# A change to a kernel

A Trainium2 kernel in raw Bass. Each change is traced through the code before it is run; then its result is given, and at the end why.

## The inputs

From the reference program:

~~~python
kernel_name = 'mk_recurrent_d2_jaxref_r8_55c615'
~~~

The reference program's inputs, by name, type and shape:

~~~text
L0_attn_x: float32 [1, 2048, 128]
L0_attn_w_dw: float32 [128, 3]
L0_attn_w_pw: float32 [128, 128]
L0_attn_w_qkv: float32 [384, 128]
L0_attn_w_o: float32 [128, 128]
L0_attn_w_gate: float32 [128, 128]
L0_attn_b_gate: float32 [128]
L0_attn_ln_g: float32 [128]
L0_attn_ln_b: float32 [128]
L0_attn_w_moe_gate: float32 [4, 128]
L0_attn_w1: float32 [4, 512, 128]
L0_attn_b1: float32 [4, 512]
L0_attn_w2: float32 [4, 128, 512]
L0_attn_b2: float32 [4, 128]
L0_ffn_Wg: float32 [128, 16]
L0_ffn_W1: float32 [16, 128, 256]
L0_ffn_b1: float32 [16, 256]
L0_ffn_W2: float32 [16, 256, 128]
L0_ffn_b2: float32 [16, 128]
L1_attn_qkv: float32 [128, 3, 16, 64]
L1_attn_q_bias: float32 [16, 64]
L1_attn_positional: float32 [32, 16, 64]
L1_attn_out_kernel: float32 [1024, 128]
L1_attn_out_bias: float32 [128]
L1_ffn_W_r: float32 [128, 128]
L1_ffn_W_k: float32 [128, 128]
L1_ffn_W_v: float32 [128, 128]
L1_ffn_mu_r: float32 [128]
L1_ffn_mu_k: float32 [128]
~~~

## The kernel

This version passes the check below. Parts that the changes do not touch are left out, as marked.

~~~python
from contextlib import ExitStack
import numpy as np
import concourse.bass as bass
from concourse import mybir
F32 = mybir.dt.float32
BF16 = mybir.dt.bfloat16
F16 = mybir.dt.float16
ACT = mybir.ActivationFunctionType
ALU = mybir.AluOpType
AX_X = mybir.AxisListType.X
AX_XY = mybir.AxisListType.XY
P = 128
T = 2048
D = 128
NT = T // P
CW = 512
NC = T // CW
# ... lines 18 to 104 left out
def layernorm(dve, step, s_ln, s_sqrt, tok, stats, mv, vare, std, rstd, newt):
# ... lines 106 to 111 left out
    dve.tensor_scalar(vare[:], mv[:, :, 1], EPS, None, ALU.add).then_inc(s_ln, 1)
    dve.wait_ge(s_sqrt, 1)
    step(dve.reciprocal(rstd[:], std[:]))
    step(dve.tensor_tensor(newt[:], rstd[:], rstd[:], ALU.mult))
    step(dve.tensor_tensor(newt[:], newt[:], vare[:], ALU.mult))
# ... lines 117 to 120 left out
def mixer0(nc, dram, keep, t0):
# ... lines 122 to 124 left out
    with ExitStack() as ctx:
# ... lines 126 to 130 left out
        vare, std, newt, nmr = (sb(n + "0", [P, NT]) for n in ("vare", "std", "newt", "nmr"))
# ... lines 132 to 161 left out
        s_ln, s_sqrt, s_norm = sem("ln_var0"), sem("ln_sqrt0"), sem("ln_ready0")
# ... lines 163 to 241 left out
        def _(pe):
# ... lines 243 to 267 left out
            def spin(k, times):
                begin(k)
                for _ in range(times):
                    pe.matmul(bank(k)[:], sel[:, 0, :], sel[:, 0:TPC, :].rearrange("p m d -> p (m d)"), start=True, stop=True)
            def finish(c, m):
                if m == 4:
                    if c == NC - 1:
                        spin(("R", c), 2)
# ... lines 276 to 281 left out
                elif m == 6:
                    if c == NC - 1:
                        spin(("O", c), 1)
# ... lines 285 to 342 left out
            def beat(u, c, m, coming, going):
                if u == SC * (NC - 1):
                    spin(("R", NC - 2), 2)
# ... lines 346 to 365 left out
            spin(("O", NC - 1), 3)
        @block.scalar
        def _(act):
# ... lines 369 to 410 left out
            def roots(k):
                r = slice(2 * TPC * k, 2 * TPC * (k + 1))
                act.wait_ge(s_ln, k + 1)
                act.activation(std[:, r], vare[:, r], ACT.Sqrt).then_inc(s_sqrt, 1)
# ... lines 415 to 431 left out
            def beat(u, c, m, coming, going):
# ... lines 433 to 448 left out
                elif HALVES_AT <= u < HALVES_AT + 2 * NC:
                    at = span((u - HALVES_AT) // 2)
                    if u % 2 == HALVES_AT % 2:
                        act.wait_ge(s_ln, 3)
                        act.activation(w1_high[:, at], w1_all[:, at], ACT.Copy, scale=scales[:, 0:1])
                    else:
                        act.activation(w1_all[:, at], w1_all[:, at], ACT.Copy, scale=scales[:, 0:1]).then_inc(s_sqrt, 1)
                elif u == UNITS + 5:
                    act.wait_ge(s_ln, 4)
                    act.activation(std[:, 0:EARLY], vare[:, 0:EARLY], ACT.Sqrt).then_inc(s_sqrt, 1)
            at_beats(beat)
        @block.gpsimd
        def _(pool):
# ... lines 462 to 490 left out
            def beat(u, c, m, coming, going):
# ... lines 492 to 498 left out
                if u == BOUND_AT + 2:
                    pool.wait_ge(s_ln, 3)
# ... lines 501 to 509 left out
        def _(dve):
# ... lines 511 to 582 left out
            def bound_scales():
                dve.wait_ge(s_rl, 1)
                step(dve.tensor_scalar(tops[:, 0:2], BOUND, 1e-30, None, ALU.max))
                dve.reciprocal(scales[:, 0:2], tops[:, 0:2]).then_inc(s_ln, 1)
# ... lines 587 to 589 left out
            def statistics_half(k):
# ... lines 591 to 599 left out
                dve.tensor_scalar(vare[:, r], mv[:, r, 1], EPS, None, ALU.add).then_inc(s_ln, 1)
                dve.wait_ge(s_sqrt, k + 1)
                step(dve.reciprocal(rstd[:, r], std[:, r]))
                step(dve.tensor_tensor(newt[:, r], rstd[:, r], rstd[:, r], ALU.mult))
                step(dve.tensor_tensor(newt[:, r], newt[:, r], vare[:, r], ALU.mult))
# ... lines 605 to 656 left out
            def early_variance():
                dve.tensor_scalar(vare[:, 0:EARLY], mv[:, 0:EARLY, 1], EPS, None, ALU.add).then_inc(s_ln, 1)
            def early_tiles():
                first = slice(0, EARLY)
                dve.wait_ge(s_sqrt, 3 + NC)
                step(dve.reciprocal(rstd[:, first], std[:, first]))
                step(dve.tensor_tensor(newt[:, first], rstd[:, first], rstd[:, first], ALU.mult))
                step(dve.tensor_tensor(newt[:, first], newt[:, first], vare[:, first], ALU.mult))
# ... lines 665 to 671 left out
            def beat(u, c, m, coming, going):
# ... lines 673 to 685 left out
                elif HALVES_AT + 2 <= u < HALVES_AT + 2 + 2 * NC and u % 2 == HALVES_AT % 2:
                    c = (u - HALVES_AT - 2) // 2
                    dve.wait_ge(s_sqrt, 3 + c)
# ... lines 689 to 708 left out
def experts0(nc, dram, keep, t0):
# ... lines 710 to 714 left out
    with ExitStack() as ctx:
# ... lines 716 to 720 left out
        vare, std, newt = (sb(n + "0b", [P, NT]) for n in ("vare", "std", "newt"))
# ... lines 722 to 747 left out
        s_ln, s_sqrt, s_hn = sem("ln_var0b"), sem("ln_sqrt0b"), sem("h_tiles")
# ... lines 749 to 1062 left out
        def _(act):
# ... lines 1064 to 1068 left out
            act.wait_ge(s_ln, 1)
            act.activation(std[:, EARLY:], vare[:, EARLY:], ACT.Sqrt).then_inc(s_sqrt, 1)
# ... lines 1071 to 1101 left out
            for n in range(len(GROUPS)):
# ... lines 1103 to 1114 left out
                elif n == ROUTED_AT + 1:
                    act.wait_ge(s_nsum, 1)
                    act.activation(ncol[:], R[0][:, 0:PAIRS], ACT.Sqrt).then_inc(s_nrt, 1)
# ... lines 1118 to 1127 left out
                elif n == ROUTED_AT + 4:
                    act.wait_ge(s_ln1, 1)
                    act.activation(std[:, 0:EARLY], vare[:, 0:EARLY], ACT.Sqrt).then_inc(s_root1, 1)
# ... lines 1131 to 1133 left out
                    act.activation(top[:], top2[:], ACT.Sqrt).then_inc(s_top, 1)
        @block.vector
        def _(dve):
# ... lines 1137 to 1188 left out
            dve.tensor_scalar(vare[:, late], mv[:, late, 1], EPS, None, ALU.add).then_inc(s_ln, 1)
            h_tiles(TPC, EARLY)
            dve.memset(counts[:], 0.0)
            dve.wait_ge(s_sqrt, 1)
            step(dve.reciprocal(rstd[:, late], std[:, late]))
            step(dve.tensor_tensor(newt[:, late], rstd[:, late], rstd[:, late], ALU.mult))
            step(dve.tensor_tensor(newt[:, late], newt[:, late], vare[:, late], ALU.mult))
# ... lines 1196 to 1303 left out
            def early_variance1():
                first = slice(0, EARLY)
                dve.tensor_scalar(vare[:, first], mv1[:, first, 1], EPS, None, ALU.add).then_inc(s_ln1, 1)
# ... lines 1307 to 1312 left out
            def early_norms1():
                first = slice(0, EARLY)
                dve.wait_ge(s_root1, 1)
                step(dve.reciprocal(rstd1[:, first], std[:, first]))
                step(dve.tensor_tensor(newt[:, first], rstd1[:, first], rstd1[:, first], ALU.mult))
                step(dve.tensor_tensor(newt[:, first], newt[:, first], vare[:, first], ALU.mult))
# ... lines 1319 to 1406 left out
def attention1(nc, dram, keep, out_dram):
# ... lines 1408 to 1413 left out
    with ExitStack() as ctx:
# ... lines 1415 to 1449 left out
        vare, std, newt = (sb(n + "1", [P, TPC]) for n in ("vare", "std", "newt"))
# ... lines 1451 to 1457 left out
        s_v, s_ln, s_sqrt, s_xn = sem("dve_step1"), sem("last_var1"), sem("last_sqrt1"), sem("xn_tiles1")
# ... lines 1459 to 1486 left out
        pro_items = [(kind, 0, c, bank.take()) for c in range(NC) for kind in ("pos", "q", "k")]
# ... lines 1488 to 1490 left out
        pro_all = pro_items + [x for a in sorted(pro_late) for x in pro_late[a] if x[3] is not None]
# ... lines 1492 to 1548 left out
        def _(sp):
# ... lines 1550 to 1579 left out
            def first_rows(c):
                staged([x[3] for x in pro_items if x[2] == c], 0)
# ... lines 1582 to 1708 left out
        def _(pe):
# ... lines 1710 to 1731 left out
                        ins = pe.matmul(out[:, at], xl[:, t], pair_w[:, 3, 0, :], start=False, stop=True)
                elif kind == "maxima":
                    pe.wait_ge(s_max, a_end(c) if ahead(p) else PRO_A + PER_A * p + {0: LEAD - NB, 1: LEAD, 2: LEAD + NB}[rel] + a_end(c))
                    ins = pe.transpose(out[0:TPC, 0:P], negm[:, rel % 2, TPC * c:TPC * (c + 1)], ident[:])
                elif kind == "turn":
                    pe.wait_ge(s_otok, 2 * NC * p + (NC + c + 2 if rel == 0 else 1))
                    for i in range(TPC):
                        ins = pe.transpose(out[:, i * P:(i + 1) * P], otok[:, TPC * c + i, :], ident[:])
                elif kind == "project":
                    _, b2, before2 = count(turn_tok, p)
                    pe.wait_ge(s_free[b2], before2 + 1)
                    w = wo[:, p + 1 + rel, :] if isinstance(p, int) else wo[:, bass.ds(p + (1 + rel), 1), :]
                    for i in range(TPC):
                        ins = pe.matmul(out[:, i * P:(i + 1) * P], oT[:, i * P:(i + 1) * P], w, start=True, stop=True)
                ins.then_inc(s_item, 1)
            def row_scores(h, a, g):
                i, cc = A_TILES[a]
                out = A[g % 2]
                diagonal = cc == i // TPC
                w = (i % TPC + 1) * P if diagonal else CW
                pe.matmul(out[:, 0:w], heads[h][QHI][0:RH, i * P:(i + 1) * P], heads[h][KHI][0:RH, cc * CW:cc * CW + w],
                          start=True, stop=True).then_inc(s_a, 1)
            def scores(h, c, j, n):
                r = max(0, j - TPC * c)
                w = CW - r * P
                out = S[n % 2]
                qh, ql, kh, kl = heads[h]
                q0, q1, k0, k1 = (c + 1) * CW - w, (c + 1) * CW, j * P, (j + 1) * P
                pe.matmul(out[:, 0:w], kh[0:KR, k0:k1], qh[0:KR, q0:q1], start=True, stop=False, skip_group_check=True)
                pe.matmul(out[:, 0:w], kl[0:RH, k0:k1], qh[0:RH, q0:q1], start=False, stop=False, skip_group_check=True)
                pe.matmul(out[:, 0:w], kh[0:RH, k0:k1], ql[0:RH, q0:q1], start=False, stop=True,
                          skip_group_check=True).then_inc(s_st, 1)
            def values(h, c, j, n):
                r = max(0, j - TPC * c)
                halved = n >= ALL - TPC * NC
                high = prob[:, n % PB, :].bitcast(BF16).rearrange("p (q e) -> p q e", e=2)
                for s in range(r, TPC):
                    cs = slice((s - r) * P, (s - r + 1) * P)
                    at = s * (HS + 1)
                    sums = A[0] if halved and s >= HALF else O[c % 2]
                    both, part = sums[:, at:at + HS + 1], sums[:, at:at + HS]
                    pe.matmul(both, high[:, cs, 1], vh[h][:, j, 0:HS + 1], start=(j == 0 and (s == 0 or halved and s == HALF)), stop=False,
                              skip_group_check=True)
                    pe.matmul(part, high[:, cs, 1], vh[h][:, j, HS + 1:VW], start=False, stop=False, skip_group_check=True)
                    ins = pe.matmul(both, plow[:, n % PB, cs], vh[h][:, j, 0:HS + 1], start=False, stop=j == TPC * c + s,
                                    skip_group_check=True)
                ins.then_inc(s_pv, 1)
            def turned_x(c):
                for i in range(TPC):
                    t = TPC * c + i
                    if t >= 2 * TPC:
                        pe.wait_ge(s_xn, t - 2 * TPC + 1)
                    ins = pe.transpose(TURNED[c][:, i * P:(i + 1) * P], early_xn[:, t, :] if c < 2 else xn[:, t, :], ident[:])
                ins.then_inc(s_turn, 1)
            def ffn(kind, c):
                n = ffn_number[(kind, c)]
                out = FFN[n % 4]
                if n == 0:
                    pe.wait_ge(s_pad, 1)
                    pe.wait_ge(s_xT, NC)
                    pe.wait_ge(s_mix, 1)
                if n >= 4:
                    pe.wait_ge(s_ffo, n - 3)
                if kind == "k_sum":
                    pe.matmul(out[:], w_mix[:, 1, 0, :], xT[:, 1 + c * CW:1 + (c + 1) * CW], start=True, stop=False)
                    ins = pe.matmul(out[:], w_mix[:, 1, 1, :], xT[:, c * CW:(c + 1) * CW], start=False, stop=True)
                elif kind == "r_sum":
                    for i in range(TPC):
                        t = c * CW + i * P
                        at = out[:, i * P:(i + 1) * P]
                        pe.matmul(at, xT[:, 1 + t:1 + t + P], w_mix[:, 0, 0, :], start=True, stop=False)
                        ins = pe.matmul(at, xT[:, t:t + P], w_mix[:, 0, 1, :], start=False, stop=True)
                else:
                    pe.wait_ge(s_kact, c + 1)
                    for i in range(TPC):
                        ins = pe.matmul(out[:, i * P:(i + 1) * P], kact[:, c % 2, i * P:(i + 1) * P], ffw[:, 2, :], start=True,
                                        stop=True)
                ins.then_inc(s_ff, 1)
            def spin(times):
                for _ in range(times):
# ... lines 1812 to 1824 stand in the diff
                if i % TPC == 0 and cc == 0:
                    pe.wait_ge(s_move[i // TPC], MOVES)
                if a >= 2:
                    pe.wait_ge(s_max, a - 1)
                row_scores(0, a, a)
                for (kind, rel, c, tok) in pro_late.get(a, ()):
                    if tok is None:
                        ffn(kind, c)
                    else:
                        item(kind, rel, c, tok, -1)
            def score_tile(p, n):
                h, (c, j) = n // NB, B_TILES[n % NB]
                if SLOTS * p + n >= 2:
                    pe.wait_ge(s_exp, SLOTS * p + n - 1)
                elif n == 0:
                    pe.wait_ge(s_ffo, len(ffn_order))
                if j == 0:
                    pe.wait_ge(s_mrow[c], 16 * (2 * p + h + 1))
                scores(h, c, j, n)
            def row_tile(p, n):
                rel, a = A_SLOTS[n]
                if p == PAIRS - 1 and rel == 2:
                    return
                i, cc = A_TILES[a]
                if i % TPC == 0 and cc == 0:
                    pe.wait_ge(s_move[i // TPC], 2 * MOVES * p + {0: MOVES, 1: 2 * MOVES, 2: 3 * MOVES}[rel])
                pe.wait_ge(s_max, PRO_A + PER_A * p + n - 1)
                row_scores(rel % 2, a, PRO_A + n)
            def slot_items(p, n):
                items = plan[p == PAIRS - 1]
                for (kind, rel, c, tok) in items[n]:
                    item(kind, rel, c, tok, p, turn_tok=turn_item(items, rel, c) if kind == "project" else None)
            def value_tile(p, m):
                h, (c, j) = m // NB, B_TILES[m % NB]
                if j == 0:
                    if 2 * NC * p + NC * h + c >= 2:
                        pe.wait_ge(s_otok, 2 * NC * p + NC * h + c)
                    if 2 * NC * p + NC * h + c == 2 * NC * PAIRS - 1:
                        pe.wait_ge(s_max, PRO_A + PER_A * (PAIRS - 1) + LEAD + NB)
                    if c == 0:
                        pe.wait_ge(s_mv[h], 16 * (p + 1))
                pe.wait_ge(s_low, SLOTS * p + m + 1)
                values(h, c, j, SLOTS * p + m)
            for n in range(0, ALL + DRAIN, 2):
                two = (n, n + 1)
                for k in two:
                    if k < ALL:
                        score_tile(*divmod(k, SLOTS))
                        row_tile(*divmod(k, SLOTS))
                        slot_items(*divmod(k, SLOTS))
                for k in two:
                    if k >= DRAIN:
                        value_tile(*divmod(k - DRAIN, SLOTS))
            for k in range(2):
                _, b, used = fin_turn[k]
                pe.wait_ge(s_free[b], used)
                pe.wait_ge(s_otok, 2 * NC * PAIRS + 1 + k)
                for i in range(HALF * k, HALF * (k + 1)):
                    ins = pe.transpose(M[b][:, i * P:(i + 1) * P], otok[:, TPC * (NC - 1) + i, :], ident[:])
                ins.then_inc(s_item, 1)
            for k in range(2):
                pe.wait_ge(s_free[fin_turn[k][1]], fin_turn[k][2] + 1)
                _, b, used = fin_project[k]
                pe.wait_ge(s_free[b], used)
                for i in range(HALF * k, HALF * (k + 1)):
                    ins = pe.matmul(M[b][:, i * P:(i + 1) * P], oT[:, i * P:(i + 1) * P], wo[:, PAIRS, :], start=True, stop=True)
                ins.then_inc(s_item, 1)
        @block.scalar
        def _(act):
            def item(kind, rel, c, tok, p, highs):
                it = max(p, 0) if isinstance(p, int) else p
                done, b, _ = count(tok, it)
                a0, a1 = c * CW, (c + 1) * CW
                if kind in ("pos", "project"):
                    return
                act.wait_ge(s_item, done)
                if kind in ("q", "k"):
                    if not ahead(p) and kind == "q":
                        act.wait_ge(s_move[c], 2 * MOVES * (p + 1))
                    if kind == "q":
                        act.activation(stage[QHI][:, a0:a1], M[b][:], ACT.Identity, bias=bq[:, p + 1:p + 2]).then_inc(s_high, 1)
                    else:
                        act.activation(stage[KHI][:, a0:a1], M[b][:], ACT.Copy).then_inc(s_high, 1)
                elif kind == "v":
                    if not ahead(p) and c == 0:
                        for h in (0, 1):
                            act.wait_ge(s_mv[h], 16 * (p + 1))
                    act.activation(stage_v[:, TPC * c:TPC * (c + 1), :, 0:HS],
                                   M[b][:].rearrange("p (n h d) -> p n h d", n=TPC, h=2), ACT.Copy).then_inc(s_high, 1)
                elif kind == "maxima":
                    if rel > 0:
                        act.wait_ge(s_mrow[c], 16 * (2 * p + rel))
                    act.activation(mrow[:, c, :], M[b][0:TPC, 0:P], ACT.Copy, scale=1.0 / M_UNIT).then_inc(s_free[b], 1)
                elif kind == "turn":
                    act.activation(oT[:], M[b][:], ACT.Copy).then_inc(s_free[b], 1)
            def high_x(c):
                act.wait_ge(s_turn, c + 1)
                act.activation(xh[:, c * CW:(c + 1) * CW], TURNED[c][:], ACT.Copy).then_inc(s_xh, 1)
            def full_x(c):
                act.wait_ge(s_xl, c + 1)
                act.activation(xT[:, 1 + c * CW:1 + (c + 1) * CW], TURNED[c][:], ACT.Copy).then_inc(s_xT, 1)
            def ffn(kind, c):
                n = ffn_number[(kind, c)]
                out = FFN[n % 4]
                act.wait_ge(s_ff, n + 1)
                if kind == "k_sum":
                    if c >= 1:
                        act.wait_ge(s_kact, c)
                    act.activation(krelu[:], out[:], ACT.Relu).then_inc(s_ffo, 1)
                    act.wait_ge(s_ffo, n + 1)
                    if c >= 2:
                        act.wait_ge(s_ff, ffn_number[("kv_sum", c - 2)] + 1)
                    act.activation(kact[:, c % 2, :], krelu[:], ACT.Square).then_inc(s_kact, 1)
                elif kind == "r_sum":
                    if c >= 2:
                        act.wait_ge(s_gate, c - 1)
                    act.activation(rsig[:, c % 2, :], out[:], ACT.Sigmoid).then_inc(s_ffo, 1)
                else:
                    if c >= 2:
                        act.wait_ge(s_gate, c - 1)
                    act.activation(kvs[:, c % 2, :], out[:], ACT.Copy).then_inc(s_ffo, 1)
            def late(a):
                for (kind, rel, c, tok) in pro_late.get(a, ()):
                    if tok is None:
                        ffn(kind, c)
                    else:
                        item(kind, rel, c, tok, -1, 0)
            high_x(0)
# ... lines 1953 to 1964 stand in the diff
                h, (c, j) = n // NB, B_TILES[n % NB]
                k, w = SLOTS * p + n, CW - max(0, j - TPC * c) * P
                act.wait_ge(s_st, k + 1)
                if k >= PB:
                    act.wait_ge(s_pv, k - PB + 1)
                act.activation(prob[:, k % PB, 0:w], S[k % 2][:, 0:w], ACT.Exp,
                               scale=sigma[:, 2 * p + h:2 * p + h + 1]).then_inc(s_exp, 1)
            def scaled(p, m):
                h, (c, j) = m // NB, B_TILES[m % NB]
                if j < TPC * (c + 1) - 1:
                    return
                g = 2 * NC * p + NC * h + c
                if h == 0 and c == 0:
                    act.wait_ge(s_item, count(turn_item(plan[p == PAIRS - 1], -1, 3), p)[0])
                if g == 0:
                    act.wait_ge(s_otok, 1)
                if g == 2 * NC * PAIRS - 1:
                    for k in range(2):
                        act.wait_ge(s_rec, g + 1 + k)
                        scaled_tiles(h, c, (O[c % 2], A[0])[k], HALF * k, HALF * (k + 1))
                        _, b, _ = fin_turn[k]
                        act.wait_ge(s_item, fin_turn[k][0] + 1)
                        at = slice(HALF * k * P, HALF * (k + 1) * P)
                        act.activation(oT[:, at], M[b][:, at], ACT.Copy).then_inc(s_free[b], 1)
                    return
                act.wait_ge(s_rec, g + 1)
                scaled_tiles(h, c, O[c % 2], 0, TPC)
            def scaled_tiles(h, c, sums, s0, s1):
                for s in range(s0, s1):
                    ins = act.activation(otok[:, TPC * c + s, HS * h:HS * (h + 1)],
                                         sums[:, s * (HS + 1):s * (HS + 1) + HS], ACT.Copy,
                                         scale=rsum[:, c % 2, s:s + 1])
                ins.then_inc(s_otok, 1)
            def negated(k):
                if k == 0:
                    act.wait_ge(s_gate, NC)
                at = slice(k % 2 * (CW // 2), (k % 2 + 1) * (CW // 2))
                g = gate[:, TPC * (k // 2):TPC * (k // 2 + 1), :].rearrange("p n d -> p (n d)")
                act.activation(negated_exp[:, k // 2, at], g[:, at], ACT.Exp, scale=-1.0).then_inc(s_silu, 1)
            for n in range(ALL + SCALE):
                if n < ALL:
                    exps(*divmod(n, SLOTS))
                    p, at = divmod(n, SLOTS)
                    for (kind, rel, c, tok) in plan[p == PAIRS - 1][at]:
                        item(kind, rel, c, tok, p, 0)
                    if n in NEGATED:
                        negated(NEGATED[n])
                if n >= SCALE:
                    scaled(*divmod(n - SCALE, SLOTS))
        @block.vector
        def _(dve):
            def item(kind, rel, c, tok, p, high):
                it = max(p, 0) if isinstance(p, int) else p
                done, b, _ = count(tok, it)
                a0, a1 = c * CW, (c + 1) * CW
                if kind in ("maxima", "turn"):
                    return
                dve.wait_ge(s_item, done)
                if kind == "pos":
                    if not ahead(p):
                        dve.wait_ge(s_plow, NC * p + c + 1)
                    ins = dve.scalar_tensor_tensor(turned[:, c, :], M[b][:], bpos[:, p + 1:p + 2], angle[:, a0:a1], ALU.add, ALU.mult)
                elif kind == "project":
                    if p == 0 and rel < 0:
                        dve.wait_ge(s_bias, 16)
                    s = acc[:, TPC * c:TPC * (c + 1), :]
                    ins = dve.tensor_tensor(s, M[b][:].rearrange("p (n d) -> p n d", d=D), s, ALU.add)
                else:
                    dve.wait_ge(s_high, HIGHS * (p + 1) + high + 1)
                    if kind == "q":
                        ins = dve.scalar_tensor_tensor(stage[QLO][:, a0:a1], M[b][:], bq[:, p + 1:p + 2], stage[QHI][:, a0:a1],
                                                       ALU.add, ALU.subtract)
                    elif kind == "k":
                        ins = dve.tensor_tensor(stage[KLO][:, a0:a1], M[b][:], stage[KHI][:, a0:a1], ALU.subtract)
                    elif kind == "v":
                        t = slice(TPC * c, TPC * (c + 1))
                        ins = dve.tensor_tensor(stage_v[:, t, :, HS + 1:VW], M[b][:].rearrange("p (n h d) -> p n h d", n=TPC, h=2),
                                                stage_v[:, t, :, 0:HS], ALU.subtract)
                ins.then_inc(s_free[b], 1)
            def join_pos(c, step, p):
                k = NC * (p + 1) + c
                a0, a1 = c * CW, (c + 1) * CW
                if step == 0:
                    dve.wait_ge(s_shift[c], 16 * (p + 2))
                    dve.tensor_tensor(shifted[:, c, :], turned[0:2 * FREQS, c, :], shifted[:, c, :], ALU.add).then_inc(s_psum, 1)
                elif step == 1:
                    dve.wait_ge(s_move[c], 2 * MOVES * (p + 1))
                    dve.wait_ge(s_psum, k + 1)
                    dve.tensor_copy(stage_pos[:, 0, a0:a1], shifted[:, c, :]).then_inc(s_phigh, 1)
                else:
                    dve.wait_ge(s_phigh, k + 1)
                    dve.tensor_tensor(stage_pos[:, 1, a0:a1], shifted[:, c, :], stage_pos[:, 0, a0:a1], ALU.subtract).then_inc(s_plow, 1)
            def row_max(h, a, g, p, head):
                i, cc = A_TILES[a]
                w = (i % TPC + 1) * P if cc == i // TPC else CW
                dve.wait_ge(s_a, g + 1 + PER_A * p)
                last = cc == i // TPC
                out = negm[:, h, i:i + 1] if last else part[:, i % 2, cc:cc + 1]
                before = 3e38
                if g + PER_A * p >= 2:
                    dve.wait_ge(s_max, g - 1 + PER_A * p)
                if cc > 0:
                    dve.wait_ge(s_max, g + PER_A * p)
                    before = part[:, i % 2, cc - 1:cc]
                if cc == 0 and not last:
                    dve.tensor_reduce(out, A[g % 2][:, 0:w], AX_X, ALU.max, negate=True).then_inc(s_max, 1)
                else:
                    add = mask_rows[:, CW + P - w:CW + P] if last else mask_rows[:, 0:w]
                    dve.tensor_tensor_reduce(junk[:, g % 2, 0:w], A[g % 2][:, 0:w], add, -1.0, before, ALU.add, ALU.min,
                                             out).then_inc(s_max, 1)
            steps = [0]
            def step(ins):
                steps[0] += 1
                ins.then_inc(s_v, 1)
                dve.wait_ge(s_v, steps[0])
            def normal(c):
                for i in range(TPC * c, TPC * (c + 1)):
                    dve.tensor_scalar(xn[:, i, :], x_tok[:, i, :], mv[:, i, 0:1], rstd[:, i:i + 1], ALU.subtract,
                                      ALU.mult).then_inc(s_xn, 1)
            def low_x(c):
                dve.wait_ge(s_xh, c + 1)
                dve.tensor_tensor(xl[:, c * CW:(c + 1) * CW], TURNED[c][:], xh[:, c * CW:(c + 1) * CW],
                                  ALU.subtract).then_inc(s_xl, 1)
            def last_statistics():
                for i in range(EARLY, NT):
                    ins = dve.bn_stats(stats[:, i, :], x_tok[:, i, :])
                step(ins)
                for i in range(EARLY, NT):
                    ins = dve.bn_aggr(mv[:, i, :], stats[:, i, :])
                step(ins)
                dve.tensor_scalar(vare[:], mv[:, EARLY:NT, 1], EPS, None, ALU.add).then_inc(s_ln, 1)
            def last_norms():
                r = rstd[:, EARLY:NT]
                dve.wait_ge(s_sqrt, 1)
                step(dve.reciprocal(r, std[:]))
                step(dve.tensor_tensor(newt[:], r, r, ALU.mult))
                step(dve.tensor_tensor(newt[:], newt[:], vare[:], ALU.mult))
                step(dve.tensor_scalar(newt[:], newt[:], -0.5, 1.5, ALU.mult, ALU.add))
                step(dve.tensor_tensor(r, r, newt[:], ALU.mult))
            highs = [0]
            def first_item(kind, rel, c, tok):
                item(kind, rel, c, tok, -1, highs[0])
# ... lines 2107 to 2127 stand in the diff
                for (kind, rel, c, tok) in pro_late.get(a, ()):
                    if tok is not None:
                        first_item(kind, rel, c, tok)
            high = highs[0]
            def inverted(p, m):
                h, (c, j) = m // NB, B_TILES[m % NB]
                if j == TPC * (c + 1) - 1:
                    dve.wait_ge(s_pv, SLOTS * p + m + 1)
                    sums = O[c % 2][:, 0:TPC * (HS + 1)].rearrange("p (s v) -> p s v", v=HS + 1)[:, :, HS]
                    if SLOTS * p + m == ALL - 1:
                        sums = A[0][:, 0:TPC * (HS + 1)].rearrange("p (s v) -> p s v", v=HS + 1)[:, :, HS]
                        dve.reciprocal(rsum[:, c % 2, HALF:TPC], sums[:, HALF:TPC]).then_inc(s_rec, 1)
                        return
                    dve.reciprocal(rsum[:, c % 2, :], sums).then_inc(s_rec, 1)
                elif SLOTS * p + m == ALL - 3:
                    dve.wait_ge(s_pv, ALL - 2)
                    sums = O[c % 2][:, 0:TPC * (HS + 1)].rearrange("p (s v) -> p s v", v=HS + 1)[:, :, HS]
                    dve.reciprocal(rsum[:, c % 2, 0:HALF], sums[:, 0:HALF]).then_inc(s_rec, 1)
            def flat(x, c):
                return x[:, TPC * c:TPC * (c + 1), :].rearrange("p n d -> p (n d)")
            def opened(c, op, k):
                w = CW // (8 if op == "inverse" else 2)
                at = slice(k * w, (k + 1) * w)
                e, g = negated_exp[:, c, at], flat(gate, c)[:, at]
                dve.wait_ge(s_silu, 2 * c + 2)
                dve.wait_ge(s_v, steps[0])
                if op == "plus":
                    ins = dve.scalar_tensor_tensor(e, e, 1.0, e, ALU.add, ALU.max)
                elif op == "inverse":
                    ins = dve.reciprocal(e, e)
                else:
                    ins = dve.tensor_tensor(g, g, e, ALU.mult)
                ins.then_inc(s_v, 1)
                steps[0] += 1
            fins = [0]
            def finished(ins):
                ins.then_inc(s_fin, 1)
                fins[0] += 1
            def finish(c):
                if fins[0] == 0:
                    dve.wait_ge(s_v, steps[0])
                kind, rel = ("project", -1) if c == NC - 1 else ("project", 0)
                tok = next(x[3] for n in range(SLOTS) for x in plan[True][n] if x[:3] == (kind, rel, c))
                dve.wait_ge(s_free[tok[1]], count(tok, PAIRS - 1)[2] + 1)
                s = flat(acc, c)
                finished(dve.tensor_tensor(s, s, flat(gate, c), ALU.mult))
                dve.wait_ge(s_fin, fins[0])
                finished(dve.tensor_tensor(s, s, flat(x_tok, c), ALU.add))
            def last_half(k):
                at = slice(HALF * k * P, HALF * (k + 1) * P)
                n, b, _ = fin_project[k]
                s, g = flat(acc, NC - 1)[:, at], flat(gate, NC - 1)[:, at]
                dve.wait_ge(s_item, n + 1)
                if k == 0:
                    dve.wait_ge(s_fin, fins[0])
                finished(dve.tensor_tensor(g, M[b][:, at], g, ALU.mult))
                dve.wait_ge(s_fin, fins[0])
                finished(dve.tensor_tensor(s, s, g, ALU.add))
            for n in range(ALL + DRAIN + 2):
                if n < ALL:
                    p, at = divmod(n, SLOTS)
                    last = p == PAIRS - 1
                    rel, a = A_SLOTS[at]
                    if not (last and rel == 2):
                        row_max(rel % 2, a, PRO_A + at, p, 2 * p + rel)
                    high = high if at else 0
                    for (kind, rel, c, tok) in plan[last][at]:
                        item(kind, rel, c, tok, p, high)
                        high += kind in ("q", "k", "v")
                    if at >= JOIN_SLOT and (at - JOIN_SLOT) % 2 == 0 and (at - JOIN_SLOT) // 2 < len(JOINS) and not last:
                        join_pos(*JOINS[(at - JOIN_SLOT) // 2], p)
                    if n in OPENED:
                        opened(*OPENED[n])
                    if last and at in FINISHED:
                        finish(FINISHED[at])
                if n >= DRAIN + 2:
                    inverted(*divmod(n - DRAIN - 2, SLOTS))
            for k in range(2):
                last_half(k)
KEEP_BOTH = [("ident", [P, P], F32), ("ones", [P, P], F32)]
# ... lines 2208 to 2303 left out
~~~

## The check

Each version is built for the chip and then run in the instruction-level simulator with its race detector on. The run must end, and the outputs must be finite and agree with the reference within bounds. A version can fail by a data race, a semaphore race, a deadlock, NaN or inf, wrong values, a read of memory that it has not written, or a refusal by the build. The simulator fills memory that was never written with NaN and refuses most reads of bytes that still belong to an earlier tile. The race detector takes semaphore waits and drains, with what follows from them, as order. Queue order serves between TensorE's matmuls and transposes, except in the row-tile case below; on another engine it does not order a compute instruction's write after an earlier compute instruction's read, whatever the distance. It also counts as data races, when nothing orders them, two engines on one PSUM bank and 32-partition quadrant, reads included; two matmuls from different row tiles of one tiling mode into one bank and quadrant; and two Pool instructions in which different Q7 cores both read or both write the same 16 partitions, the cores being counted from each operand's start partition. A wait on an engine's compute instruction covers its earlier compute instructions. Most reads of SBUF or PSUM bytes last written under another tensor's name are refused, padding included.

## Change 1, to the kernel above

~~~diff
--- before.py
+++ after.py
@@ -1812,13 +1812,14 @@
                     pe.matmul(A[1][:], pair_w[:, 0, 0, :], pair_w[:, 0:2, :, :].rearrange("p k h q -> p (k h q)"), start=True,
                               stop=True)
             turned_x(0)
+            turned_x(1)
             for c in range(NC):
-                if c + 1 < NC:
-                    turned_x(c + 1)
                 if c > 0:
-                    spin(6)
+                    spin(3)
                 for (kind, rel, c2, tok) in pro_items[3 * c:3 * c + 3]:
                     item(kind, rel, c2, tok, -1)
+                if c + 2 < NC:
+                    turned_x(c + 2)
             pe.wait_ge(s_table, 64)
             for a in range(PRO_A):
                 i, cc = A_TILES[a]
@@ -1953,12 +1954,12 @@
             for c in range(NC):
                 if c + 1 < NC:
                     high_x(c + 1)
+                if c == 1:
+                    act.wait_ge(s_ln, 1)
+                    act.activation(std[:], vare[:], ACT.Sqrt).then_inc(s_sqrt, 1)
                 for (kind, rel, c2, tok) in pro_items[3 * c:3 * c + 3]:
                     item(kind, rel, c2, tok, -1, 0)
                 full_x(c)
-                if c == 0:
-                    act.wait_ge(s_ln, 1)
-                    act.activation(std[:], vare[:], ACT.Sqrt).then_inc(s_sqrt, 1)
             for a in range(PRO_A):
                 late(a)
             def exps(p, n):
@@ -2107,21 +2108,22 @@
                 highs[0] += kind in ("q", "k", "v")
             dve.memset(xT[:, 0:1], 0.0).then_inc(s_pad, 1)
             low_x(0)
+            low_x(1)
             first_item(*pro_items[0])
             normal(2)
-            last_statistics()
             for x in pro_items[1:3]:
                 first_item(*x)
-            low_x(1)
-            first_item(*pro_items[3])
+            low_x(2)
+            last_statistics()
+            for x in pro_items[3:6]:
+                first_item(*x)
             last_norms()
             normal(3)
-            for x in pro_items[4:6]:
+            for x in pro_items[6:9]:
                 first_item(*x)
-            for c in range(2, NC):
-                low_x(c)
-                for x in pro_items[3 * c:3 * c + 3]:
-                    first_item(*x)
+            low_x(3)
+            for x in pro_items[9:12]:
+                first_item(*x)
             dve.wait_ge(s_mask, 16)
             for a in range(PRO_A):
                 row_max(0, a, a, 0, 0)
~~~

### Trace

1. The diff, hunk by hunk.
 - PE prologue: `turned_x(1)` moves ahead of the loop, `turned_x(c + 2)` moves to the end of trip c, and `spin(6)` becomes `spin(3)`. It touches the TURNED banks, A[1], s_xn, s_turn, s_item.
 - ACT prologue: the `ACT.Sqrt` over `vare`/`std` with `act.wait_ge(s_ln, 1)` moves from after `full_x(0)` to trip c = 1, between `high_x(2)` and the c1 items.
 - DVE prologue: `low_x(1)` comes before the first item, `low_x(2)` and `last_statistics()` follow items 0-2, items 3-5 come before `last_norms()` and `normal(3)`, then items 6-8, `low_x(3)`, items 9-11. It touches s_xh, s_xl, s_xn, s_ln, s_sqrt, s_v, s_high, s_free.

2. PE order by hand, NC = 4.
 Before: T0; trip 0: T1, items c0; trip 1: T2, spin 6, items c1; trip 2: T3, spin 6, items c2; trip 3: spin 6, items c3.
 After: T0, T1; trip 0: items c0, T2; trip 1: spin 3, items c1, T3; trip 2: spin 3, items c2 (c + 2 = 4, no transpose); trip 3: spin 3, items c3.
 The sequences are identical except for the spin count. Each spin is a matmul onto A[1] with `start=True, stop=True` and carries no increment in the printed lines, so no semaphore total changes. The later `row_scores` into A[1] also starts afresh and follows on TensorE, whose matmuls complete in program order.

3. Does any wait now lose its producer through a cycle? The three queues, traced.
 ACT: high 0, high 1, q0, k0, full 0, high 2, wait s_ln 1, Sqrt, q1, k1, full 1, high 3, q2, k2, full 2, q3, k3, full 3.
 DVE: low 0, low 1, pos0, normal(2), q0, k0, low 2, statistics, pos1, q1, k1, last_norms, normal(3), pos2, q2, k2, low 3, pos3, q3, k3.
 First trips: T0 and T1 use `early_xn` (t < 8, so no s_xn wait) and give s_turn = 2. ACT then gives s_xh = 1, 2, and DVE low 0, low 1 give s_xl = 1, 2. Nothing in high 1 depends on DVE, so placing low 1 ahead of pos0 closes no loop.

4. Can the middle trip stop? PE's T2 waits `s_xn` for t - 7 = 1..4. `normal(2)` supplies these four after pos0, and pos0 needs only PE's first item, issued before T2. Thereafter s_turn = 3.
 ACT reaches high 2 after q0, k0 (PE items) and full 0 (s_xl 1). It gives s_xh = 3, which DVE low 2 awaits. Only then does DVE run `last_statistics`, which gives s_ln = 1. ACT's new Sqrt wait stands after high 2, so the chain is high 2, low 2, statistics, Sqrt. If the Sqrt had stayed after `full_x(0)`, ACT would have waited for s_ln while DVE waited for high 2; the move is what avoids that circle.

5. Do items 3-5 before `last_norms` block? DVE q1 waits `s_high` at index 2 + 1 = 3, and k1 waits 4. ACT gives these after Sqrt, whose s_ln increment DVE has already issued before pos1. PE items c1 follow T2 and the spins, and do not need normal(3) in the printed lines. `last_norms` then waits s_sqrt 1, already due.
 normal(3) brings s_xn to 8. T3 waits 12 - 7 = 5 up to 8, and stands on PE after items c1, which DVE consumed earlier. ACT high 3 waits s_turn 4 after q1, k1 and full 1 (s_xl 2). No cycle.

6. Last trips: PE items c2 follow T3, and ACT q2, k2 follow high 3. DVE pos2, q2, k2 need s_high 5 and 6. Then low 3 waits s_xh 4, already issued by ACT before q2. full 2 needs s_xl 3, from low 2. Items c3 need xl part 3 from low 3, which precedes them on DVE. full 3 needs s_xl 4, and s_xT reaches 4 for `pe.wait_ge(s_xT, NC)`. All waits end.

7. Are the counting semaphores still matched to order? Item order stays 0-11 on all engines, so `highs[0]` takes 0..5 for q, k of c = 0..2 and 6, 7 for c3. s_xl, s_xh and s_xT rise in c order, s_xn by tiles 8-11 then 12-15. s_v is stepped in program order: two steps in `last_statistics`, five in `last_norms`, each waited on at once. No increment has a second source in these lines.

8. Data hazards from the moved DVE work. `vare` is written by the tensor_scalar and read by ACT after s_ln, then by `last_norms` after s_sqrt, which follows that. `std` is written by ACT and read after s_sqrt 1. `normal(2)` uses columns 8-11 of mv and rstd; the late statistics write from EARLY on, and vare's width TPC = 4 fixes EARLY at 12, so the columns are disjoint. normal(3) reads rstd after its last step's wait.

9. PSUM. Is there a moment when two engines share a TURNED bank? For each c: PE writes, s_turn, ACT high reads, s_xh, DVE low reads, s_xl, ACT full reads. DVE low 1 against ACT full 0 touch TURNED[1] and TURNED[0]. The bank table is left out, but if those two shared a bank, T1 would already follow T0 there with no wait in the passing order, so they are separate. At low 2, ACT may only be waiting on s_ln, with full 1 still to come. Low 3 reads TURNED[3] while ACT may be in full 2 on another bank. The Trainium skill makes the hazard one of bank and quadrant, and this per-bank chain holds it apart.

10. Lost implied order: s_xl 2 no longer implies that q0, k0 and the statistics are done. What could have leaned on it? M bank reuse goes through `s_free[b]`, incremented by each DVE item; the PE item's own wait lines are partly left out, but project and later turns show waits on `s_free`. full 1 touches TURNED[1] and xT only. s_xn 4 and s_xn 8 now cover more DVE work than before.

11. Weighing: the riskiest change is DVE low 2 ahead of `last_statistics`, closed by ACT's `if c == 1:` Sqrt standing after `high_x(c + 1)`. The hidden M-bank waits leave a small doubt. The forecast is a pass.

Verdict before the run: it passes the check (chance of passing: 93 in 100).

### Result

The version passed the check. It also gave the right result on a Trainium2 chip.

## Why change 1 passed

A near version deadlocked:

~~~text
DeadlockException: Deadlock detected!
simulate(): machine quiescent with 60 timeline(s) still parked — deadlock:
  core 0 I-19115: parked on SemWait { wait: SyncWait { sync_type: semaphore, id: 206, ant_name: Some("last_var1"), wait_mode: sem_ge_imm, wait_value: Some(1), wait_reg: None }, receive_overhead_ns: 8 }
  core 0 I-21910: parked on SemWait { wait: SyncWait { sync_type: semaphore, id: 239, ant_name: Some("x_high"), wait_mode: sem_ge_imm, wait_value: Some(3), wait_reg: None }, receive_overhead_ns: 7 }
[cut]
~~~

From that version to this one:

~~~diff
--- before.py
+++ after.py
@@ -1955,10 +1955,10 @@
                 if c + 1 < NC:
                     high_x(c + 1)
+                if c == 1:
+                    act.wait_ge(s_ln, 1)
+                    act.activation(std[:], vare[:], ACT.Sqrt).then_inc(s_sqrt, 1)
                 for (kind, rel, c2, tok) in pro_items[3 * c:3 * c + 3]:
                     item(kind, rel, c2, tok, -1, 0)
                 full_x(c)
-                if c == 0:
-                    act.wait_ge(s_ln, 1)
-                    act.activation(std[:], vare[:], ACT.Sqrt).then_inc(s_sqrt, 1)
             for a in range(PRO_A):
                 late(a)
~~~

The weakest place is the DVE order `low_x(2)` then `last_statistics()`. `low_x(2)` begins with `dve.wait_ge(s_xh, c + 1)`, a wait for 3, and only ACT's `high_x(2)` brings that third increment. `last_statistics()` ends with the only printed increment that ACT's `act.wait_ge(s_ln, 1)` can meet in the prologue. So ACT must issue `high_x(2)` before it waits for `s_ln`.

The new block under `if c == 1:` does this. It stands after `high_x(c + 1)`, which is `high_x(2)` in that trip.

The near version differs only here: its Sqrt followed `full_x(0)`, ahead of `high_x(2)`. Its message shows "last_var1" parked at 1 and "x_high" parked at 3, which are ACT's wait and, by name and value, DVE's `low_x(2)`. Each queue held the other's increment behind its own wait.

The passing kernel before the change had the early Sqrt too, but there `last_statistics()` came before `low_x(1)` and `low_x(2)`, so nothing circled. The rule comes from the code and the message: each engine takes its own queue in order, so a wait holds back every later increment on that engine.

The trace in hindsight. The forecast was right. Step 4 decided it: it traced high 2, low 2, statistics, Sqrt, and stated that a Sqrt left after `full_x(0)` would close the circle, which is what the near version's run shows. The counts recompute: `s_xn` waits 1 to 4 and 5 to 8, `s_high` waits 3 to 6, two and five `s_v` steps. Steps 9 and 10 rested partly on left-out lines, the TURNED bank table and the PE items' own waits; the pass settles for the simulator that neither races, and the chip run gave the right result.

To carry over. When work is reordered on one engine's queue, list for each moved wait which engine supplies it, and check that the supplier does not first wait for something now placed behind that wait.
